# A change to a kernel

A Trainium2 kernel in raw Bass. Each change is traced through the code before it is run; then its result is given, and at the end why.

## The inputs

From the reference program:

~~~python
kernel_name = 'mk_adaln_d1_jaxref_r4_24379b'
_drawn_inputs = setup_inputs
def setup_inputs(seed: int=0):
    np.random.seed(seed)
    _w = jnp.asarray
    def _L0_attn_setup():
        import jax, jax.numpy as jnp
        import numpy as np
        H = 1024
        D = H // 4
        key = jax.random.key(seed)
        k1, k2, k3, k4, k5 = jax.random.split(key, 5)
        x = jax.random.normal(k1, (4, 1024, H), dtype=jnp.float32)
        s_in = 1.0 / np.sqrt(H)
        Wqkv = jax.random.normal(k2, (H, 3 * D), dtype=jnp.float32) * s_in
        bqkv = jax.random.normal(k3, (3 * D,), dtype=jnp.float32) * 0.01
        Wo = jax.random.normal(k4, (D, H), dtype=jnp.float32) * (1.0 / np.sqrt(D))
        bo = jax.random.normal(k5, (H,), dtype=jnp.float32) * 0.01
        return {'x': x, 'Wqkv': Wqkv, 'bqkv': bqkv, 'Wo': Wo, 'bo': bo}
    _L0_attn_in = _L0_attn_setup()
    def _L0_ffn_setup():
        import jax, jax.numpy as jnp
        import numpy as np
        LORA_RANK = 16
        LORA_ALPHA = 16
        LORA_SCALE = LORA_ALPHA / LORA_RANK
        key = jax.random.key(seed)
        k1, k2, k3, k4, k5 = jax.random.split(key, 5)
        B, S, D_IN, D_OUT, N_LORA, R = (8, 512, 1024, 1024, 3, LORA_RANK)
        std = 1.0 / np.sqrt(D_IN)
        x = jax.random.normal(k1, (B, S, D_IN), dtype=jnp.float32)
        weight = jax.random.truncated_normal(k2, -3.0, 3.0, (D_OUT, D_IN), dtype=jnp.float32) * std
        bias = jax.random.normal(k3, (D_OUT,), dtype=jnp.float32) * 0.01
        lora_A = jax.random.normal(k4, (N_LORA, R, D_IN), dtype=jnp.float32) * std
        lora_B = jax.random.normal(k5, (N_LORA, D_OUT, R), dtype=jnp.float32) * 0.02
        lora_start_indices = jnp.arange(4, dtype=jnp.int64) * 2
        return {'x': x, 'weight': weight, 'bias': bias, 'lora_A': lora_A, 'lora_B': lora_B, 'lora_start_indices': lora_start_indices}
    _L0_ffn_in = _L0_ffn_setup()
    _L0_c = _w((lambda *s: np.random.randn(*s).astype(np.float32) * 0.05)(4, 1024))
    _L0_wmod = _w((lambda *s: np.random.randn(*s).astype(np.float32) * 0.05)(1024, 6 * 1024) * 1024 ** (-0.5))
    _d = {'L0_attn_x': _L0_attn_in['x'], 'L0_attn_Wqkv': _L0_attn_in['Wqkv'], 'L0_attn_bqkv': _L0_attn_in['bqkv'], 'L0_attn_Wo': _L0_attn_in['Wo'], 'L0_attn_bo': _L0_attn_in['bo'], 'L0_ffn_weight': _L0_ffn_in['weight'], 'L0_ffn_bias': _L0_ffn_in['bias'], 'L0_ffn_lora_A': _L0_ffn_in['lora_A'], 'L0_ffn_lora_B': _L0_ffn_in['lora_B'], 'L0_ffn_lora_start_indices': _L0_ffn_in['lora_start_indices'], 'L0_c': _L0_c, 'L0_wmod': _L0_wmod}
    _x0 = _d['L0_attn_x']
    _d['L0_attn_x'] = jax.random.normal(jax.random.fold_in(jax.random.key(seed), 1), (4, 1024, 1024), dtype=_x0.dtype)
    del _x0
    return _d
def setup_inputs(seed=0):
    import zlib
    import numpy as np
    out = dict(_drawn_inputs(seed))
    spreads = {}
    factors = {'L0_attn_Wqkv': 3.772,
     'L0_attn_bqkv': 8.0,
     'L0_attn_Wo': 3.732,
     'L0_attn_bo': 64.0,
     'L0_ffn_bias': 64.0,
     'L0_ffn_lora_A': 4.094,
     'L0_ffn_lora_B': 4.12}
    for name, (base, spread) in spreads.items():
        noise = np.random.default_rng([zlib.crc32(name.encode()), seed]).standard_normal(out[name].shape)
        drawn = base * np.exp(spread * noise) if base else spread * noise
        out[name] = jnp.asarray(drawn.astype(out[name].dtype))
    for name, factor in factors.items():
        out[name] = (out[name] * factor).astype(out[name].dtype)
    return out
~~~

## The kernel

This version passes the check below. Parts that the changes do not touch are left out, as marked.

~~~python
from contextlib import ExitStack
import numpy as np
import concourse.bass as bass
from concourse import mybir
F32 = mybir.dt.float32
F32R = mybir.dt.float32r
I32 = mybir.dt.int32
ALU = mybir.AluOpType
ACT = mybir.ActivationFunctionType
AX_X = mybir.AxisListType.X
P = 128
B, S, H = 4, 1024, 1024
D = H // 4
CT = H // P
DT = D // P
BANK = 512
CHUNK = 512
QT = S // P
MODS = 6
SA, CA, GA, SB, CB, GB = range(MODS)
NL, RANK = 3, 16
LO_ROW = 64
WM = 7
EPS = 1e-5
SCALE = float(D) ** -0.5
LAST = B - 1
# ... lines 27 to 43 left out
FIRST = [
# ... lines 45 to 63 left out
ATTENTION = [
# ... lines 65 to 87 left out
ENTER_SECOND = [
# ... lines 89 to 108 left out
SECOND = [
# ... lines 110 to 140 left out
END = [
# ... lines 142 to 150 left out
PROJECTIONS = ("Q", "K", "V", "gates", "gate", "row", "wo_lo")
LAST_ATTENTION = [entry for entry in ATTENTION if entry[0] not in PROJECTIONS]
def build_block(nc, x, wqkv, bqkv, wo, bo, w2, bias, lora_a, lora_b, starts, c, wmod,
                k_ident, k_sel, k_pick, k_which, y):
    with ExitStack() as ctx:
        def sb(name, shape, dt=F32, at=ctx):
            return at.enter_context(nc.sbuf_tensor(name, shape, dt))
        def sem(name):
            return ctx.enter_context(nc.semaphore(name))
        x1_dram = nc.dram_tensor("x1_dram", [B * S, H], F32, kind="Internal").ap()
        w2t_dram = nc.dram_tensor("w2t_dram", [2 * CT // 2, P, 2 * BANK], F32, kind="Internal").ap()
        lora_dram = nc.dram_tensor("lora_dram", [2, P, H], F32, kind="Internal").ap()
        pair = {n: ctx.enter_context(nc.psum_tensor(f"pair{n}", [P, 2 * BANK], F32)) for n in "ABCD"}
# ... lines 164 to 216 left out
            row_bc = sb("row_bc", [P, H], at=first)
            q_hi = sb("q_hi", [P, DT, S], F32R, at=first)
            q_lo = sb("q_lo", [P, DT, S], F32R, at=first)
            k_hi = sb("k_hi", [P, DT, S], F32R, at=first)
            k_lo = sb("k_lo", [P, DT, S], F32R, at=first)
            v_hi = sb("v_hi", [P, QT, D], F32R, at=first)
            v_lo = sb("v_lo", [P, QT, D], F32R, at=first)
        w2_hi = sb("w2_hi", [P, CT, H], F32R)
        w2_lo = sb("w2_lo", [P, CT, H], F32R)
        gate_bc = sb("gate_bc", [P, H])
        row2_bc = sb("row2_bc", [P, H])
        a_stack = sb("a_stack", [P, H], F32R)
        b_stack = sb("b_stack", [P, H], F32R)
        a_used = sb("a_used", [P, H], F32R)
        b_used = sb("b_used", [P, H], F32R)
        pick = sb("pick", [P, 2, P])
        pick_b = sb("pick_b", [P, 2, P], F32R)
        w2t = sb("w2t", [P, 2, 2 * BANK])
        w_sum = sb("w_sum", [P, 2, 2 * BANK])
        res = sb("res", [P, 4, 2 * BANK])
        gated = sb("gated", [P, 2 * BANK])
        w2_rows = gated_alias = None
        w2_rows = res
        ld_const = sem("ld_const")
        ld_c = sem("ld_c")
        ld_lora = sem("ld_lora")
        ld_wm = [sem(f"ld_wm{i}") for i in range(WM)]
        ld_w = [sem(f"ld_w{i}") for i in range(4)]
        ld_xs = [sem(f"ld_xs{i}") for i in range(2)]
        ld_xr = [sem(f"ld_xr{i}") for i in range(2)]
        ld_wo = sem("ld_wo")
        st_x1 = [sem(f"st_x1_{i}") for i in range(2)]
        st_lora = sem("st_lora")
        ld_stack = sem("ld_stack")
        ld_rows = [sem(f"ld_rows{i}") for i in range(2)]
        st_w2t = [sem(f"st_w2t{i}") for i in range(2)]
        ld_w2t = [sem(f"ld_w2t{i}") for i in range(2)]
        ld_res = [sem(f"ld_res{i}") for i in range(4)]
        st_y = [sem(f"st_y{i}") for i in range(4)]
        v_step = sem("v_step")
        g_step = sem("g_step")
        zeroed = sem("zeroed")
        c_expd = sem("c_expd")
        c_silu = sem("c_silu")
        c_turned = sem("c_turned")
        c_ready = sem("c_ready")
        lora_turned = sem("lora_turned")
        lora_hi = sem("lora_hi")
        lora_lo = sem("lora_lo")
        mod_used = sem("mod_used")
        mod_copied = sem("mod_copied")
        mod_turned = sem("mod_turned")
        mod_made = sem("mod_made")
        w_hi_made = sem("w_hi_made")
        w_lo_made = sem("w_lo_made")
        wo_turned = sem("wo_turned")
        wo_row_made = sem("wo_row_made")
        bn_made = sem("bn_made")
        mv_made = sem("mv_made")
        var_eps = sem("var_eps")
        rstd_made = sem("rstd_made")
        x_normed = sem("x_normed")
        h_turned = sem("h_turned")
        h_affine = sem("h_affine")
        h_hi_made = sem("h_hi_made")
        h_lo_made = sem("h_lo_made")
        q_done, k_done, v_done = sem("q_done"), sem("k_done"), sem("v_done")
        q_hi_made, k_hi_made, v_hi_made = sem("q_hi_made"), sem("k_hi_made"), sem("v_hi_made")
        q_lo_made, k_lo_made, v_lo_made = sem("q_lo_made"), sem("k_lo_made"), sem("v_lo_made")
        gates_made = sem("gates_made")
        gate_done = sem("gate_done")
        wo_gated = sem("wo_gated")
        wo_hi_made = sem("wo_hi_made")
        wo_lo_made = sem("wo_lo_made")
        row_done = sem("row_done")
        row_made = sem("row_made")
        s_done = sem("s_done")
        max_made = sem("max_made")
        exp_made = sem("exp_made")
        r_total_made = sem("r_total_made")
        pt_done = sem("pt_done")
        pt_hi_made = sem("pt_hi_made")
        pt_lo_made = sem("pt_lo_made")
        pv_done = sem("pv_done")
        o_hi_made = sem("o_hi_made")
        o_lo_made = sem("o_lo_made")
        o_done = sem("o_done")
        residual_made = sem("residual_made")
        x1_made = sem("x1_made")
        picks_made = sem("picks_made")
        pick_done = sem("pick_done")
        picked_made = sem("picked_made")
        gates2_made = sem("gates2_made")
        gate2_done = sem("gate2_done")
        gate2_made = sem("gate2_made")
        row2_done = sem("row2_done")
        row2_made = sem("row2_made")
        w2_turned = sem("w2_turned")
        w2t_made = sem("w2t_made")
        lora_done = sem("lora_done")
        w_sum_made = sem("w_sum_made")
        w2_hi_made = sem("w2_hi_made")
        w2_lo_made = sem("w2_lo_made")
        f_done = sem("f_done")
        residual2_made = sem("residual2_made")
        y_gated = sem("y_gated")
        y_made = sem("y_made")
        def round_no(stage, b, j, r):
            return 4 * (b + 1) + 2 * j + r + stage * 2 * 2 * B
        def turn_no(stage, b, j, r, half):
            return 2 * round_no(stage, b, j, r) + half
        def f_no(b, j, h, p):
            return QT * (b if j else b + 1) + 4 * j + 2 * h + p
        def wait(eng, s, value):
            if not isinstance(value, int) or value > 0:
                eng.wait_ge(s, value)
        def wait_emptied(eng, before, b, stage):
            if before is None:
                return
            what, i, turn = before
            if turn == LAST:
                b, stage = LAST, 0
            else:
                b = b + turn
            s, value = {
                "turn_c": lambda: (c_ready, 1),
                "turn_lora": lambda: (lora_lo, 2),
                "mod": lambda: (mod_copied, i[0] + 1),
                "mod_turn": lambda: (mod_made, i[0] + 1),
                "turn_wo": lambda: (wo_row_made, 1),
                "T": lambda: (h_affine, 4 * turn_no(stage, b, *i) + 4),
                "Q": lambda: (q_lo_made, 2 * (2 * (b + 1) + i[0]) + 2),
                "K": lambda: (k_lo_made, 2 * (2 * (b + 1) + i[0]) + 2),
                "V": lambda: (v_lo_made, 2 * (b + 1) + i[0] + 1),
                "gate": lambda: (wo_gated, DT * (b + 1) + DT),
                "row": lambda: (row_made, b + 2),
                "S": lambda: (exp_made, QT * b + i[0] + 1),
                "PT": lambda: (pt_lo_made, QT * b + i[0] + 1),
                "PV": lambda: (o_lo_made, 2 * b + i[0] + 1),
                "O": lambda: (x1_made, QT * b + i[0] + 1),
                "pick_a": lambda: (picked_made, 2 * (b + 1) + 1),
                "pick_b": lambda: (picked_made, 2 * (b + 1) + 2),
                "gate2": lambda: (gate2_made, b + 2),
                "row2": lambda: (row2_made, b + 2),
                "turn_w": lambda: (w2t_made, i[0] + 1),
                "W": lambda: (w_sum_made, 8 * (b + 1) + i[0] + 1),
                "F": lambda: (y_gated, f_no(b, *i) + 1),
            }[what]()
            wait(eng, s, value)
        block = ctx.enter_context(nc.Block())
        @block.sync
        def _(sp):
            def load_xs(stage, b, j, r):
                wait(sp, h_turned, turn_no(stage, b, j, r, 0))
                src = x if stage == 0 else x1_dram
                if stage == 1:
                    for i in range(2):
                        wait(sp, st_x1[i], 16 * QT // 2 * (b + 2))
                for i in range(2):
                    row = (b + 1) * S + j * CHUNK + (2 * r + i) * P
                    sp.dma_start(xs[:, i, :], src[bass.ds(row, P), :]).then_inc(ld_xs[i], 16)
            def load_wm(n, q):
                slot, k = n % WM, n % CT
                wait(sp, mod_used, n - WM + 1)
                sp.dma_start(wm[:, slot, :], wmod[k * P:(k + 1) * P, q * H:(q + 1) * H]).then_inc(ld_wm[slot], 16)
            def load_residual(b, t):
                wait(sp, st_x1[t % 2], 16 * (QT // 2 * b + t // 2))
                sp.dma_start(xr[:, t % 2, :], x[bass.ds(b * S + t * P, P), :]).then_inc(ld_xr[t % 2], 16)
            def load_wo(b):
                wait(sp, pt_done, QT * (b + 1))
                sp.dma_start(probs[:, :, :], wo.rearrange("(d p) n -> p d n", p=P)).then_inc(ld_wo, 16)
            sp.dma_start(ident[:, :], k_ident).then_inc(ld_const, 16)
            sp.dma_start(sel[:, :], k_sel).then_inc(ld_const, 16)
            for k in range(WM):
                load_wm(k, CA)
            load_xs(0, -1, 0, 0)
            load_wm(WM, CA)
            for k in range(4):
                load_wm(CT + k, SA)
            for n in range(2):
                sp.dma_start(w_raw[:, 2 * n:2 * n + 2, :], wqkv[2 * n * P:(2 * n + 2) * P, :].rearrange(
                    "(c p) n -> p c n", p=P)).then_inc(ld_w[n], 16)
            for k in range(4, CT):
                load_wm(CT + k, SA)
            for n in range(2, 4):
                sp.dma_start(w_raw[:, 2 * n:2 * n + 2, :], wqkv[2 * n * P:(2 * n + 2) * P, :].rearrange(
                    "(c p) n -> p c n", p=P)).then_inc(ld_w[n], 16)
            load_xs(0, -1, 0, 1)
            load_xs(0, -1, 1, 0)
            for k in range(CT):
                load_wm(2 * CT + k, GA)
                if k == 3:
                    load_xs(0, -1, 1, 1)
            for s, q in ((3, SB), (4, CB), (5, GB)):
                for k in range(CT):
                    load_wm(s * CT + k, q)
            sp.wait_ge(mod_used, MODS * CT)
            load_wo(-1)
            def attention_loads(b, last):
                load_xs(*((1, -1) if last else (0, b)), 0, 0)
                load_residual(b, 0)
                load_residual(b, 1)
                load_xs(*((1, -1) if last else (0, b)), 0, 1)
                load_residual(b, 2)
                load_residual(b, 3)
                load_xs(*((1, -1) if last else (0, b)), 1, 0)
                load_residual(b, 4)
                load_residual(b, 5)
                load_xs(*((1, -1) if last else (0, b)), 1, 1)
                load_residual(b, 6)
                if not last:
                    load_wo(b)
                load_residual(b, 7)
            sp.wait_ge(mod_made, MODS)
            with sp.Fori(0, B - 1) as b:
                attention_loads(b, False)
            attention_loads(LAST, True)
            sp.wait_ge(o_done, QT * B)
            for i in range(2):
                sp.wait_ge(st_x1[i], 16 * QT // 2 * B)
            sp.dma_start(pick[:, :, :], k_pick.rearrange("s p n -> p s n")).then_inc(ld_stack, 16)
            sp.dma_start(a_stack[:, :].bitcast(F32), lora_dram[0]).then_inc(ld_stack, 16)
            sp.dma_start(b_stack[:, :].bitcast(F32), lora_dram[1]).then_inc(ld_stack, 16)
            def load_rows(n):
                h, cp = n // 4, n % 4
                wait(sp, w2_turned, n - 1)
                src = w2[h * BANK:(h + 1) * BANK, cp * 2 * P:(cp + 1) * 2 * P]
                sp.dma_start(w2_rows[:, n % 2, :].rearrange("p (o c) -> p o c", o=4),
                             src.rearrange("(o p) c -> p o c", p=P)).then_inc(ld_rows[n % 2], 16)
            def store_w2t(n):
                sp.wait_ge(w2t_made, n + 1)
                sp.dma_start(w2t_dram[n], w2t[:, n % 2, :]).then_inc(st_w2t[n % 2], 16)
            load_rows(0)
            load_rows(1)
            for n in range(8):
                if n + 2 < 8:
                    load_rows(n + 2)
                store_w2t(n)
            def load_w2t(b, n):
                wait(sp, w_sum_made, 8 * (b + 1) + n - 1)
                sp.wait_ge(st_w2t[n % 2], 16 * 4)
                sp.dma_start(w2t[:, n % 2, :], w2t_dram[n]).then_inc(ld_w2t[n % 2], 16)
            def load_res(b, j, h, p):
                n = f_no(b, j, h, p)
                slot = 2 * h + p
                batch = b if j else b + 1
                if j == 0 and isinstance(b, int) and b < 0:
                    if slot < 2:
                        sp.wait_ge(w2_turned, 8)
                else:
                    sp.wait_ge(st_y[slot], 16 * (2 * batch + j))
                row = batch * S + j * CHUNK + p * 2 * P
                src = x1_dram[bass.ds(row, 2 * P), h * BANK:(h + 1) * BANK].rearrange("(t p) n -> p t n", p=P)
                sp.dma_start(res[:, slot, :].rearrange("p (t n) -> p t n", t=2), src).then_inc(ld_res[slot], 16)
            for slot in (2, 3, 0, 1):
                load_res(-1, 0, slot // 2, slot % 2)
            with sp.Fori(0, B - 1) as b:
                load_xs(1, b, 0, 0)
                load_res(b, 1, 0, 0)
                load_res(b, 1, 0, 1)
                load_w2t(b, 0)
                load_w2t(b, 1)
                load_xs(1, b, 0, 1)
                load_res(b, 1, 1, 0)
                load_res(b, 1, 1, 1)
                load_w2t(b, 2)
                load_w2t(b, 3)
                load_res(b, 0, 0, 0)
                load_w2t(b, 4)
                load_xs(1, b, 1, 0)
                load_w2t(b, 5)
                load_res(b, 0, 0, 1)
                load_w2t(b, 6)
                load_w2t(b, 7)
                load_res(b, 0, 1, 0)
                load_res(b, 0, 1, 1)
                load_xs(1, b, 1, 1)
            for h in range(2):
                for p in range(2):
                    load_res(LAST, 1, h, p)
        @block.gpsimd
        def _(pool):
            nc.gpsimd.memset(power[:, :], -0.5).then_inc(g_step, 1)
            nc.gpsimd.memset(eps[:, :], EPS).then_inc(g_step, 1)
            pool.wait_ge(zeroed, 3)
            pool.dma_start(c_rows[0:B, :], c).then_inc(ld_c, 16)
            for at in (0, LO_ROW):
                pool.dma_start(a_raw[at:at + NL * RANK, :], lora_a.rearrange("n r d -> (n r) d")).then_inc(ld_lora, 16)
                for n in range(NL):
                    pool.dma_start(b_raw[:, :, at + n * RANK:at + (n + 1) * RANK],
                                   lora_b[n].rearrange("(t p) r -> p t r", p=P)).then_inc(ld_lora, 16)
            pool.dma_start(start_i[:, :], starts.partition_broadcast(P)).then_inc(ld_lora, 16)
            pool.dma_start(which[:, :], k_which).then_inc(ld_lora, 16)
            pool.dma_start(bqkvT[:, :], bqkv.rearrange("(f p) -> p f", p=P),
                               allow_slow_non_contiguous=True).then_inc(ld_lora, 16)
            pool.dma_start(boT[:, :], bo.rearrange("(f p) -> p f", p=P),
                               allow_slow_non_contiguous=True).then_inc(ld_lora, 16)
            pool.dma_start(biasT[:, :], bias.rearrange("(f p) -> p f", p=P),
                               allow_slow_non_contiguous=True).then_inc(ld_lora, 16)
            pool.wait_ge(lora_lo, 2)
            pool.dma_start(lora_dram[0], a_both[:, :].bitcast(F32)).then_inc(st_lora, 16)
            pool.dma_start(lora_dram[1], b_both[:, :].bitcast(F32)).then_inc(st_lora, 16)
            def step(entry, b, stage, prep):
                what, i = entry[0], entry[1]
                if what == "stats":
                    n = round_no(*prep, *i)
                    pool.wait_ge(mv_made, 2 * n + 2)
                    nc.gpsimd.tensor_tensor(rstd[:, 0, :], mv[:, :, 1], eps[:, :], ALU.add).then_inc(var_eps, 1)
                    pool.wait_ge(var_eps, n + 1)
                    nc.gpsimd.tensor_tensor(rstd[:, 1, :], rstd[:, 0, :], power[:, :], ALU.pow).then_inc(rstd_made, 1)
                elif what == "radd":
                    t = i[0]
                    pool.wait_ge(ld_xr[t % 2], 16 * (QT // 2 * b + t // 2 + 1))
                    pool.wait_ge(row_made, b + 1)
                    xt = xr[:, t % 2, :]
                    nc.gpsimd.tensor_tensor(xt, xt, row_bc[:, :], ALU.add).then_inc(residual_made, 1)
                elif what == "store":
                    t = i[0]
                    pool.wait_ge(x1_made, QT * b + t + 1)
                    pool.dma_start(x1_dram[bass.ds(b * S + t * P, P), :], xr[:, t % 2, :]).then_inc(st_x1[t % 2], 16)
                elif what == "radd2":
                    j, h, p = i
                    n = f_no(b, j, h, p)
                    slot, batch = 2 * h + p, (b if j else b + 1)
                    pool.wait_ge(ld_res[slot], 16 * (2 * batch + j + 1))
                    pool.wait_ge(row2_made, batch + 1)
                    rt = res[:, slot, :].rearrange("p (t n) -> p t n", t=2)
                    row = row2_bc[:, h * BANK:(h + 1) * BANK].unsqueeze(1).to_broadcast([P, 2, BANK])
                    nc.gpsimd.tensor_tensor(rt, rt, row, ALU.add).then_inc(residual2_made, 1)
                elif what == "y_store":
                    j, h, p = i
                    n = f_no(b, j, h, p)
                    slot, batch = 2 * h + p, (b if j else b + 1)
                    pool.wait_ge(y_made, n + 1)
                    dst = y[bass.ds(batch * S + j * CHUNK + p * 2 * P, 2 * P), h * BANK:(h + 1) * BANK]
                    pool.dma_start(dst.rearrange("(t p) n -> p t n", p=P),
                                   res[:, slot, :].rearrange("p (t n) -> p t n", t=2)).then_inc(st_y[slot], 16)
            pool.wait_ge(g_step, 2)
            for entry in FIRST:
                step(entry, -1, 0, (0, -1))
            with pool.Fori(0, B - 1) as b:
                for entry in ATTENTION:
                    step(entry, b, 0, (0, b))
            for entry in LAST_ATTENTION:
                step(entry, LAST, 0, (1, -1))
            for entry in ENTER_SECOND:
                step(entry, -1, 1, (1, -1))
            with pool.Fori(0, B - 1) as b:
                for entry in SECOND:
                    step(entry, b, 1, (1, b))
            for entry in END:
                step(entry, LAST, 1, (1, LAST))
            for slot in range(4):
                pool.wait_ge(st_y[slot], 16 * 2 * B)
            pool.wait_ge(st_lora, 32)
        @block.scalar
        def _(act):
            def emptied_copy(dst, src, made):
                nc.scalar.activation(dst, src, ACT.Copy).then_inc(made, 1)
            def step(entry, b, stage, prep):
                what, i = entry[0], entry[1]
                ps = pair[entry[2]] if len(entry) > 2 else None
                if what == "turn_lora":
                    act.wait_ge(ld_lora, 16 * 13)
                    nc.scalar.activation(a_both[:, :], a_raw[:, :], ACT.Copy).then_inc(lora_hi, 1)
                    act.wait_ge(lora_turned, 1)
                    nc.scalar.activation(b_both[:, :], ps[:, :], ACT.Copy).then_inc(lora_hi, 1)
                elif what == "mod":
                    act.wait_ge(mod_used, CT * (i[0] + 1))
                    wait(act, mod_turned, i[0])
                    emptied_copy(mod_rows[:, :], ps[:, :], mod_copied)
                elif what == "w_split":
                    n = i[0]
                    act.wait_ge(ld_w[n], 16)
                    c2 = slice(2 * n, 2 * n + 2)
                    nc.scalar.activation(w_hi[:, c2, 0:D], w_raw[:, c2, 0:D], ACT.Copy, scale=SCALE).then_inc(w_hi_made, 1)
                    nc.scalar.activation(w_hi[:, c2, D:], w_raw[:, c2, D:], ACT.Copy).then_inc(w_hi_made, 1)
                elif what == "T":
                    j, r, half = i
                    n = turn_no(*prep, *i)
                    act.wait_ge(h_turned, n + 1)
                    if stage == 0 and entry in FIRST and i == (1, 0, 0):
                        act.wait_ge(st_lora, 32)
                    for sub in range(2):
                        wait(act, h_lo_made, 2 * n + sub)
                        for cc in range(2):
                            ct = 4 * half + 2 * sub + cc
                            nc.scalar.activation(affine[:, cc, :], ps[:, (2 * sub + cc) * 2 * P:(2 * sub + cc + 1) * 2 * P],
                                                 ACT.Identity, bias=cur[:, 1, ct:ct + 1],
                                                 scale=cur[:, 0, ct:ct + 1]).then_inc(h_affine, 1)
                        act.wait_ge(h_affine, 4 * n + 2 * sub + 2)
                        ct = 4 * half + 2 * sub
                        nc.scalar.activation(h_hi[j][:, ct:ct + 2, 2 * r * P:2 * (r + 1) * P], affine[:, :, :],
                                             ACT.Copy).then_inc(h_hi_made, 1)
                elif what in ("Q", "K"):
                    n = 2 * (b + 1) + i[0]
                    done, made, dst, col = (q_done, q_hi_made, q_hi, 0) if what == "Q" else (k_done, k_hi_made, k_hi, DT)
                    act.wait_ge(done, n + 1)
                    for m in range(DT):
                        nc.scalar.activation(dst[:, m, i[0] * CHUNK:(i[0] + 1) * CHUNK], ps[:, m * BANK:(m + 1) * BANK],
                                             ACT.Identity, bias=bqkvT[:, col + m:col + m + 1]).then_inc(made, 1)
                elif what == "V":
                    act.wait_ge(v_done, 2 * (b + 1) + i[0] + 1)
                    emptied_copy(v_hi[:, 4 * i[0]:4 * i[0] + 4, :], ps[:, :], v_hi_made)
                elif what == "gate":
                    for d in range(DT):
                        act.wait_ge(wo_gated, DT * (b + 1) + d + 1)
                        nc.scalar.activation(wo_hi[:, d, :], probs[:, d, :], ACT.Copy).then_inc(wo_hi_made, 1)
                elif what == "row":
                    act.wait_ge(row_done, b + 2)
                    wait(act, residual_made, QT * (b + 1))
                    emptied_copy(row_bc[:, :], ps[:, :], row_made)
                elif what == "S":
                    t = i[0]
                    act.wait_ge(max_made, QT * b + t + 1)
# ... lines 632 to 675 left out
            def n_slot(i):
                return i[0] % 2
# ... lines 678 to 692 left out
            def link(ins):
                chain[0] += 1
                ins.then_inc(v_step, 1)
                dve.wait_ge(v_step, chain[0])
# ... lines 697 to 902 left out
            def product3(out, left, right, first, last):
                nc.tensor.matmul(out, left[0], right[0], start=first, stop=False)
                nc.tensor.matmul(out, left[0], right[1], start=False, stop=False)
                return nc.tensor.matmul(out, left[1], right[0], start=False, stop=last)
            def both(hi, lo, *where):
                return hi[(slice(None),) + where], lo[(slice(None),) + where]
            def spread(ps, col, done):
                for ct in range(CT):
                    last = nc.tensor.transpose(ps[:, ct * P:(ct + 1) * P], col[:, ct:ct + 1].to_broadcast([P, P]), ident[:, :])
                last.then_inc(done, 1)
# ... lines 913 to 1083 left out
_INS = [
# ... lines 1085 to 1087 left out
def kernel(**inputs):
# ... lines 1089 to 1092 left out
    def give(name, a):
        arrays[f"in_{name}"] = a
        args.append(nc.dram_tensor(f"in_{name}", a.shape, mybir.dt.from_np(a.dtype), kind="ExternalInput").ap())
# ... lines 1096 to 1104 left out
    out = nc.dram_tensor("out_y", (B * S, H), F32, kind="ExternalOutput").ap()
# ... lines 1106 to 1109 left out
~~~

## The check

Each version is built for the chip and then run in the instruction-level simulator with its race detector on. The run must end, and the outputs must be finite and agree with the reference within bounds. A version can fail by a data race, a semaphore race, a deadlock, NaN or inf, wrong values, a read of memory that it has not written, or a refusal by the build. The simulator fills memory that was never written with NaN and refuses most reads of bytes that still belong to an earlier tile.

## Change 1, to the kernel above

~~~diff
--- before.py
+++ after.py
@@ -414,8 +414,6 @@
             load_wo(-1)
             def attention_loads(b, last):
                 load_xs(*((1, -1) if last else (0, b)), 0, 0)
-                load_residual(b, 0)
-                load_residual(b, 1)
                 load_xs(*((1, -1) if last else (0, b)), 0, 1)
                 load_residual(b, 2)
                 load_residual(b, 3)
@@ -427,7 +425,12 @@
                 if not last:
                     load_wo(b)
                 load_residual(b, 7)
+                if not last:
+                    load_residual(b + 1, 0)
+                    load_residual(b + 1, 1)
             sp.wait_ge(mod_made, MODS)
+            load_residual(0, 0)
+            load_residual(0, 1)
             with sp.Fori(0, B - 1) as b:
                 attention_loads(b, False)
             attention_loads(LAST, True)
~~~

### Trace

1. The diff, in order.
 - Hunk 1 removes `load_residual(b, 0)` and `load_residual(b, 1)` from between the first two `load_xs` calls. It touches `xr` slots 0 and 1, `ld_xr[0..1]` and waits on `st_x1[0..1]`.
 - Hunk 2a adds `load_residual(b + 1, 0)` and `(b + 1, 1)` at the end of the body when `not last`.
 - Hunk 2b adds `load_residual(0, 0)` and `(0, 1)` after `sp.wait_ge(mod_made, MODS)`.

2. Is each tile loaded once and in order? The prologue loads batch 0, t=0 and 1. Body b=0 loads t=2..7 of batch 0, then t=0,1 of batch 1. Body b=1 ends with t=0,1 of batch 2, and body b=2 with t=0,1 of batch 3. The LAST call loads t=2..7 of batch 3 and nothing further. The order per slot is still t=0,2,4,6 and 1,3,5,7 in each batch, so 16 loads per slot remain.

3. Do the counts still match? Pool waits `ld_xr[t % 2] >= 16 * (QT // 2 * b + t // 2 + 1)`. For batch 0, t=0 that is 16, given by the prologue. For batch 1, t=0 it is 80, the fifth load on slot 0, issued at the end of body 0. For batch 3, t=7 it is 256, the sixteenth. All match.

4. Can an early load overwrite a tile in use? `load_residual(b + 1, 0)` waits `st_x1[0] >= 16 * 4 * (b + 1)`. For b=0 that is 64, the stores of t=0,2,4,6, so the store of tile 6 has landed. Slot 1 waits for 64 on `st_x1[1]`, up to tile 7. For b=2 both wait for 192, the batch 2 total. These are the old thresholds for those loads. The Trainium skill's DMA page says that data has landed only at the full 16. Each wait demands whole multiples, and only one store and one load per slot can be in flight, so no mixed increments fill a wait.

5. Does the removed position drop a wait? SP formerly passed `load_xs(0, b, 0, 0)`, `h_turned >= 8*(b+1)`, before loading tile 0. For b>=1 the store waits alone guard `xr`. For b=0 the store value is 0 and `wait` skips it, so only `mod_used >= 48` and `mod_made >= 6` stand before the first write. Could `xr` share bytes with a start-up buffer? Its allocation is left out. Any sharing with `wm` or `mod_rows` is covered by those two waits; for other buffers the printed lines show neither sharing nor its absence. This stays a residual uncertainty.

6. Can SP now block itself? In body 0 the new tail waits for the stores of tiles 6 and 7 of batch 0 before `load_xs(0, 1, 0, 0)`. Store 7 needs `x1_made` 8, with residual tile 7, which was issued just before the tail. The preparation inside body 0 uses `(0, b)`, rounds 4..7, whose four `load_xs` calls precede the tail. The next batch's gate needs `load_wo(0)`, also earlier. The rows loaded after the tail belong to rounds 8..11, used by body 1. In body 2 the tail waits for batch 2's last stores, and the LAST call's `load_xs(1, -1, 0, 0)` serves the last pass. No cycle appears. The ATTENTION list is left out, but `store` and `radd` compute with their own b, so tile 7 of batch b belongs to body b.

7. Does `load_residual(b, 7)` before the tail close a loop? It waits for 16*(4b+3) on `st_x1[1]`, tile 5, whose load came earlier. `load_residual(b + 1, 1)` waits for tile 7 only after that load is issued. Consistent.

8. Are the operands legal? `b + 1` inside `Fori` is an expression; `load_xs` and `load_wo` already use `(b + 1)` in row offsets and waits. The largest row is 3*1024+128+127 = 3327, below 4096. Shapes and memory are unchanged, and `x` is an input that nothing writes.

9. Does later work rely on the old order? `load_xs(1, -1, ...)` carries its own `st_x1 >= 64` waits, and the second phase begins after `o_done` and all the stores. `load_wo(-1)` still comes before the loop. Nothing there moves.

10. Weighing: counts, slots and batches line up, and the new tail only delays `load_xs`. The riskiest access is the first write of `xr`, ahead of `h_turned >= 8`; the line before it is `sp.wait_ge(mod_made, MODS)`. A race through a hidden overlap is possible but unsupported. The later early loads are closed by the wait in `load_residual`. The forecast is a pass.

Verdict before the run: it passes the check (chance of passing: 83 in 100).

### Result

The version passed the check.

## Why change 1 passed

A near version deadlocked:

~~~text
DeadlockException: Deadlock detected!
simulate(): machine quiescent with 7 timeline(s) still parked — deadlock:
  Core 0: PL waits for SP, SP waits for PL.
  The program has branches, so an instruction said to be still to come may never run.
  Core 0: PL is stuck at I-656 (EventSemaphore, just before kernel.py:530): ld_xr0 (Sem116) is 0 and must be >= 16. SP I-221 (DMACopy, kernel.py:384) would add 16, but comes 1 instruction after I-6752, where SP is stuck; 5 more instructions would add to it.
[cut]
~~~

From that version to this one:

~~~diff
--- before.py
+++ after.py
@@ -426,5 +426,10 @@
                     load_wo(b)
                 load_residual(b, 7)
+                if not last:
+                    load_residual(b + 1, 0)
+                    load_residual(b + 1, 1)
             sp.wait_ge(mod_made, MODS)
+            load_residual(0, 0)
+            load_residual(0, 1)
             with sp.Fori(0, B - 1) as b:
                 attention_loads(b, False)
~~~

The weakest point of the move is that tiles 0 and 1 of a batch are no longer loaded in that batch's own trip. Batch 0 gets them from `load_residual(0, 0)` and `load_residual(0, 1)` before the loop. Batches 1 to 3 get them from `load_residual(b + 1, 0)` and `load_residual(b + 1, 1)` at the end of the trips b = 0, 1, 2. Each slot receives 16 loads, and Pool's largest wait is 16 * (4 * 3 + 3 + 1) = 256.

The near version lacks exactly these four calls. Its first load on slot 0 is `load_residual(0, 2)`, which waits for `st_x1[0]` to reach 16. That needs the store of tile 0, which needs tile 0's `radd`, and that waits for `ld_xr[0]` at 16. The message shows this cycle: PL holds at `ld_xr0` 0, needing 16, and SP stands one instruction before I-221, which would add 16. I-221 is likely tile 2's load. It and "5 more" are the three loads t = 2, 4, 6 in the loop body and in the last call.

The rule comes from the code: slot loads wait for earlier stores, so the first load must have no store to wait for. Early overwriting is stopped by `wait(sp, st_x1[t % 2], 16 * (QT // 2 * b + t // 2))`, which asks for 64, 128 and 192 in the tails. The Trainium skill's DMA page says the full increment means the data has landed.

On a chip. No chip run of this version is shown, and a pass in the simulator leaves that open.

The trace in hindsight. The forecast was right. Step 2 decided it, listing a load for every tile, with steps 4 and 6 closing overwriting and blocking. Step 5 is false in "only `mod_used >= 48` and `mod_made >= 6` stand before the first write". SP also issued `load_xs(0, -1, 1, 1)` earlier, whose `wait` on `h_turned` is for turn_no(0, -1, 1, 1, 0) = 6. The conclusion does not change. Step 5's doubt about shared bytes rested on left-out allocations; the pass settles it for the simulator only. Step 6 relied partly on the left-out `ATTENTION` list; the run ended without a deadlock.

To carry over. When loads move from a loop trip to the tail of the previous trip, check that the first trip is primed before the loop, that every later one is fed, and that each moved load's slot-reuse wait can be met by work already loaded.
